# A change to a kernel

A Trainium2 kernel in Tile for eight cores. Each change is traced through the code before it is run; then its result is given, and at the end why.

## The reference

~~~python
import numpy as np
import jax
import jax.numpy as jnp
def _softmax(x, axis=-1):
    return jax.nn.softmax(x, axis=axis)
def _gelu(x):
    return jax.nn.gelu(x, approximate=True)
def _silu(x):
    return jax.nn.silu(x)
def _sigmoid(x):
    return jax.nn.sigmoid(x)
def _layernorm(x, axis=-1, eps=1e-05):
    m = jnp.mean(x, axis=axis, keepdims=True)
    v = jnp.var(x, axis=axis, keepdims=True)
    return (x - m) / jnp.sqrt(v + eps)
def _scatter_add(tgt, idx, src, axis=0):
    return tgt.at[idx].add(src)
def _segment_sum(src, seg, n):
    return jax.ops.segment_sum(src, seg, n)
kernel_name = 'mk_adj_preln_d1_adj_r2_b7f4cd'
def setup_float32(seed: int=0):
    np.random.seed(seed)
    _w = jnp.asarray
    def _rec_inputs():
        import jax
        import jax.numpy as jnp
        _gk = jax.random.key(0)
        x = -0.0005207 + 1.001 * jax.random.normal(jax.random.fold_in(_gk, 1), (4096, 128), jnp.float32)
        _a = jax.random.bernoulli(jax.random.fold_in(_gk, 2), 0.00195312, (4096, 4096))
        _a = jnp.logical_or(_a, jnp.swapaxes(_a, -1, -2))
        _a = jnp.logical_or(_a, jnp.eye(4096, dtype=bool))
        _af = _a.astype(jnp.float32)
        adj = _af
        return (x, adj)
    x, adj = _rec_inputs()
    def _L0_gnn_setup():
        import jax, jax.numpy as jnp
        import numpy as np
        N = 4096
        EMB = 128
        EDGE_P = 0.004
        LN_EPS = 1e-05
        def _layernorm(h, g, b):
            mu = jnp.mean(h, axis=-1, keepdims=True)
            var = jnp.mean(jnp.square(h - mu), axis=-1, keepdims=True)
            return (h - mu) * jax.lax.rsqrt(var + LN_EPS) * g + b
        key = jax.random.key(0)
        ks = jax.random.split(key, 10)
        x = jax.random.normal(ks[0], (N, EMB), dtype=jnp.float32)
        adj = (jax.random.uniform(ks[1], (N, N)) < EDGE_P).astype(jnp.float32)
        adj = jnp.fill_diagonal(adj, 1.0, inplace=False)
        s = 1.0 / np.sqrt(EMB)
        W1 = jax.random.normal(ks[2], (EMB, EMB), dtype=jnp.float32) * s
        b1 = jax.random.normal(ks[3], (EMB,), dtype=jnp.float32) * s
        W2 = jax.random.normal(ks[4], (EMB, EMB), dtype=jnp.float32) * s
        b2 = jax.random.normal(ks[5], (EMB,), dtype=jnp.float32) * s
        W3 = jax.random.normal(ks[6], (EMB, EMB), dtype=jnp.float32) * s
        b3 = jax.random.normal(ks[7], (EMB,), dtype=jnp.float32) * s
        ones = jnp.ones((EMB,), jnp.float32)
        zeros = jnp.zeros((EMB,), jnp.float32)
        return {'x': x, 'adj': adj, 'W1': W1, 'b1': b1, 'W2': W2, 'b2': b2, 'W3': W3, 'b3': b3, 'g1': ones, 'be1': zeros, 'g2': ones, 'be2': zeros, 'g3': ones, 'be3': zeros}
    _L0_gnn_all = _L0_gnn_setup()
    _L0_gnn_in = {k: v for k, v in _L0_gnn_all.items() if k in ('W1', 'b1', 'W2', 'b2', 'W3', 'b3', 'g1', 'be1', 'g2', 'be2', 'g3', 'be3')}
    del _L0_gnn_all
    return {'x': x, 'adj': adj, 'L0_gnn_W1': _L0_gnn_in['W1'], 'L0_gnn_b1': _L0_gnn_in['b1'], 'L0_gnn_W2': _L0_gnn_in['W2'], 'L0_gnn_b2': _L0_gnn_in['b2'], 'L0_gnn_W3': _L0_gnn_in['W3'], 'L0_gnn_b3': _L0_gnn_in['b3'], 'L0_gnn_g1': _L0_gnn_in['g1'], 'L0_gnn_be1': _L0_gnn_in['be1'], 'L0_gnn_g2': _L0_gnn_in['g2'], 'L0_gnn_be2': _L0_gnn_in['be2'], 'L0_gnn_g3': _L0_gnn_in['g3'], 'L0_gnn_be3': _L0_gnn_in['be3']}
def reference_float32(x, adj, L0_gnn_W1, L0_gnn_b1, L0_gnn_W2, L0_gnn_b2, L0_gnn_W3, L0_gnn_b3, L0_gnn_g1, L0_gnn_be1, L0_gnn_g2, L0_gnn_be2, L0_gnn_g3, L0_gnn_be3):
    import jax
    import jax.numpy as jnp
    def _L0_gnn_ref(x, adj, W1, b1, W2, b2, W3, b3, g1, be1, g2, be2, g3, be3):
        import jax, jax.numpy as jnp
        import numpy as np
        N = 4096
        EMB = 128
        EDGE_P = 0.004
        LN_EPS = 1e-05
        def _layernorm(h, g, b):
            mu = jnp.mean(h, axis=-1, keepdims=True)
            var = jnp.mean(jnp.square(h - mu), axis=-1, keepdims=True)
            return (h - mu) * jax.lax.rsqrt(var + LN_EPS) * g + b
        dinv = jnp.sum(adj, axis=-1) ** (-0.5)
        A = adj * dinv[:, None] * dinv[None, :]
        h1 = x @ W1 + b1
        n1 = _layernorm(jax.nn.relu(A @ h1) + h1, g1, be1)
        h2 = n1 @ W2 + b2
        n2 = _layernorm(jax.nn.relu(A @ h2) + n1, g2, be2)
        h3 = n2 @ W3 + b3
        n3 = _layernorm(jax.nn.relu(A @ h3) + n2, g3, be3)
        return n3
    h = jnp.maximum(_layernorm(x, axis=-1), 0.0)
    x = x + _L0_gnn_ref(h, adj, L0_gnn_W1, L0_gnn_b1, L0_gnn_W2, L0_gnn_b2, L0_gnn_W3, L0_gnn_b3, L0_gnn_g1, L0_gnn_be1, L0_gnn_g2, L0_gnn_be2, L0_gnn_g3, L0_gnn_be3)
    return x
_drawn_inputs = setup_float32
def setup_float32(seed=0):
    import zlib
    import numpy as np
    out = dict(_drawn_inputs(seed))
    spreads = {'L0_gnn_g1': (1.0, 0.2),
     'L0_gnn_be1': (0.0, 0.1),
     'L0_gnn_g2': (1.0, 0.2),
     'L0_gnn_be2': (0.0, 0.1),
     'L0_gnn_g3': (1.0, 0.2),
     'L0_gnn_be3': (0.0, 0.1)}
    factors = {}
    for name, (base, spread) in spreads.items():
        noise = np.random.default_rng([zlib.crc32(name.encode()), seed]).standard_normal(out[name].shape)
        drawn = base * np.exp(spread * noise) if base else spread * noise
        out[name] = jnp.asarray(drawn.astype(out[name].dtype))
    for name, factor in factors.items():
        out[name] = (out[name] * factor).astype(out[name].dtype)
    return out
def setup_inputs():
    return {k: jnp.asarray(v).astype(jnp.bfloat16) for k, v in setup_float32(0).items()}
def reference(**inputs):
    out = reference_float32(**{k: v.astype(jnp.float32) for k, v in inputs.items()})
    return jax.tree.map(lambda v: v.astype(jnp.bfloat16), out)
~~~

## The kernel

This version passes the check below.

~~~python
import concourse.bass as bass
import concourse.tile as tile
from concourse import mybir
F32 = mybir.dt.float32
BF16 = mybir.dt.bfloat16
ALU = mybir.AluOpType
ACTF = mybir.ActivationFunctionType
R = 8
NB = 4
E = 128
EPS = 1e-5
GROUPS = [list(range(8))]
ON_PE = range(6)
ACT_EVAC = (0, 2, 4, 6, 8, 10, 12, 14)
ENGINES = {mybir.EngineType.PE, mybir.EngineType.DVE, mybir.EngineType.Activation, mybir.EngineType.Pool,
           mybir.EngineType.SP}
CORES = ("core_a", "core_b", "hbm")
def input_shard_spec():
    return {"x": (CORES, None), "adj": (CORES, None)}
def kernel(tc, ins, outs):
    nc = tc.nc
    P = "L0_gnn_"
    ins = {k: (v[:] if len(v.shape) == 1 else v[:, :]) for k, v in ins.items()}
    out = outs[0][:, :]
    adj_v = ins["adj"].rearrange("(b p) c -> b p c", b=NB)
    x_v = ins["x"].rearrange("(b p) e -> p b e", b=NB)
    x_4 = ins["x"].rearrange("(p j) e -> p j e", j=4)
    with tc.sbuf_pool(name="sb", bufs=1) as sb, \
         tc.sbuf_pool(name="adjp", bufs=16) as adjp, \
         tc.psum_pool(name="pst", bufs=3) as pst, \
         tc.psum_pool(name="psa", bufs=1) as psa, \
         tc.psum_pool(name="psm", bufs=1) as psm:
        def S(shape, dt, name):
            return sb.tile(shape, dt, name=name)
        adj_sb = [None] * 16
        junk = S([128, 1024], BF16, "junk")
        junka = S([128, 1024], BF16, "junka")
        part = S([128, 17], F32, "part")
        x_sb = S([128, NB, E], BF16, "x_sb")
        hold = S([128, 1], BF16, "hold")
        xf = S([128, 4, E], BF16, "xf")
        W = [S([128, E], BF16, f"w{l}") for l in range(3)]
        bb = [S([128, E], BF16, f"bb{l}") for l in range(3)]
        gcol = [S([128, 1], BF16, f"gc{l}") for l in range(2)]
        bcol = [S([128, 1], BF16, f"bc{l}") for l in range(2)]
        grow = [S([128, E], BF16, f"gr{l}") for l in range(3)]
        brow = [S([128, E], BF16, f"br{l}") for l in range(3)]
        def row(name):
            return ins[P + name].unsqueeze(0).to_broadcast([128, E])
        def col(name):
            return ins[P + name].unsqueeze(1)
        recv = [[S([128, R, E], BF16, f"rv{l}_{b}") for b in range(NB)] for l in range(3)]
        fin = [S([64, R, 2, E], BF16, f"fin{b}") for b in range(NB)]
        shared = [t[:] for r_ in recv for t in r_] + [t[:] for t in fin]
        ov = out.rearrange("(r b p q) e -> b p r q e", r=R, b=NB, q=2)
        adjT = [S([128, R * NB, 128], BF16, f"adjT{b}") for b in range(NB)]
        deg4, sqd4, dinv4, epsd4, epsdd4 = [S([128, NB], F32, n) for n in ("deg", "sqd", "dinv", "epsd", "epsdd")]
        deg, sqd, dinv, epsd, epsd2 = [[t[:, b:b + 1] for b in range(NB)] for t in (deg4, sqd4, dinv4, epsd4, epsdd4)]
        res = [None] * NB
        bd = [[None] * NB, [None] * NB]
        bed = [[None] * NB, [None] * NB]
        xo = [None] * NB
        Wf, bf = [None, None], [None, None]
        def lhs(a, r, b):
            return adjT[a][:, NB * r + b, :]
        with tc.collective(replica_groups=GROUPS, shared_outs=shared, sems=17) as cc, \
             tc.manual_schedule(engines=ENGINES):
            def exchange(dst, src, k):
                inc = cc.remote_dma_broadcast_einops(
                    dst, src, remote_sem=cc.sems[k], repeat="R p f -> S p R f")
                cc.wait_inc(cc.sems[k], inc, acquire=[dst])
            wz = S([128, 512], BF16, "wz")
            nc.vector.memset(wz[:], 0.0)
            wp = psa.tile([128, 512], F32, name="wp", tag="acc2")
            def warm_pe(n):
                for _ in range(n):
                    nc.tensor.matmul(wp[:], lhsT=wz[:, :128], rhs=wz[:], start=True, stop=True)
            idb = S([128, 128], BF16, "idb")
            nc.gpsimd.memset(idb[:], 0.0)
            nc.gpsimd.affine_select(out=idb[:], in_=idb[:], compare_op=ALU.not_equal, fill=1.0,
                                    base=0, pattern=[[-1, 128]], channel_multiplier=1)
            b1r = S([128, E], BF16, "b1r")
            nc.gpsimd.memset(b1r[:], 0.0)
            oner = S([128, 128], BF16, "oner")
            nc.gpsimd.memset(oner[:], 1.0)
            ones = S([128, 1], BF16, "ones")
            nc.vector.memset(ones[:], 1.0)
            mhalf = S([128, 1], F32, "mhalf")
            nc.vector.memset(mhalf[:], -0.5)
            epsc = S([128, 1], F32, "epsc")
            nc.vector.memset(epsc[:], EPS)
            def load(k, after=None):
                adj_sb[k] = adjp.tile([128, 1024], BF16, name="adj", tag="adj")
                n = 2 if k == 15 else 1
                for h in range(n):
                    w = 1024 // n
                    c0 = k % 4 * 1024 + h * w
                    d = nc.sync.dma_start(out=adj_sb[k][:, h * w:h * w + w], in_=adj_v[k // 4, :, c0:c0 + w])
                    if after is not None:
                        tc.add_manual_dep(d.ins, after.ins.name,
                                          mybir.DependencyInfo(mybir.DependencyClass.Sync, mybir.DependencyReason.DATA),
                                          reason="load behind the broadcast")
                        after = None
            def late_loads():
                for l in range(2):
                    nc.sync.dma_start(out=W[l + 1][:], in_=ins[P + f"W{l+2}"])
                    nc.sync.dma_start(out=gcol[l][:], in_=col(f"g{l+1}"))
                    nc.sync.dma_start(out=bcol[l][:], in_=col(f"be{l+1}"))
                    nc.sync.dma_start(out=bb[l + 1][:], in_=row(f"b{l+2}"))
                for l in range(3):
                    nc.sync.dma_start(out=grow[l][:], in_=row(f"g{l+1}"))
                    nc.sync.dma_start(out=brow[l][:], in_=row(f"be{l+1}"))
                nc.sync.dma_start(out=x_sb[:], in_=x_v)
            warm = S([128, 1], F32, "warm")
            nc.scalar.activation(warm[:], epsc[:], ACTF.Sqrt)
            h0 = S([128, NB, E], BF16, "h0")
            h0t = S([128, 128 * NB], BF16, "h0t")
            st0 = S([128, NB, 6], F32, "st0")
            mv0 = S([128, NB, 2], F32, "mv0")
            rs0 = S([128, NB], F32, "rs0")
            nm0 = S([128, 1], F32, "nm0")
            def l0_stats():
                for b in range(NB):
                    nc.vector.bn_stats(st0[:, b, :], xf[:, b, :])
                for b in range(NB):
                    nc.vector.bn_aggr(mv0[:, b, :], st0[:, b, :])
            def l0_sqrt():
                nc.scalar.activation(rs0[:], mv0[:, :, 1], ACTF.Sqrt, bias=epsc[:])
            def l0_norm():
                nc.vector.reciprocal(rs0[:], rs0[:])
                nc.vector.scalar_tensor_tensor(nm0[:], mv0[:, 3, 0:1], -1.0, rs0[:, 3:4], op0=ALU.mult, op1=ALU.mult)
                for b in range(3):
                    eng = nc.vector if b < 2 else nc.gpsimd
                    eng.tensor_scalar(h0[:, b, :], xf[:, b, :], mv0[:, b, 0:1], rs0[:, b:b + 1],
                                      op0=ALU.subtract, op1=ALU.mult)
            def l0_norm3():
                nc.scalar.activation(h0[:, 3, :], xf[:, 3, :], ACTF.Identity, bias=nm0[:], scale=rs0[:, 3:4])
            def l0_t():
                pt = psa.tile([128, NB, 128], BF16, name="l0t", tag="acc0")
                for b in range(NB):
                    nc.tensor.transpose(pt[:, b, :], h0[:, b, :], idb[:])
                nc.vector.tensor_scalar(h0t[:].rearrange("k (p j) -> k j p", j=4), pt[:], 0.0, None, op0=ALU.max)
            h1 = [None] * NB
            def l0_mm():
                pm = psa.tile([128, NB, E], F32, name="l0m", tag="acc3")
                for b in range(NB):
                    nc.tensor.matmul(pm[:, b, :], lhsT=oner[:], rhs=b1r[:], start=True, stop=False)
                    nc.tensor.matmul(pm[:, b, :], lhsT=h0t[:, 128 * b:128 * b + 128], rhs=W[0][:], start=False, stop=True)
                    h1[b] = pm[:, b, :]
            cen = S([128, 128], BF16, "cen")
            G, bcb = [None, None], [None, None]
            def fold_prep(l):
                gcf = S([128, 1], F32, f"gcf{l}")
                nc.vector.tensor_copy(gcf[:], gcol[l][:])
                bcb[l] = S([128, 128], BF16, f"bcb{l}")
                nc.vector.tensor_copy(bcb[l][:], bcol[l][:].to_broadcast([128, 128]))
                G[l] = S([128, E], BF16, f"G{l}")
                nc.vector.tensor_scalar(G[l][:], W[l + 1][:], gcf[:], None, op0=ALU.mult)
            def fold(l):
                pm = pst.tile([128, 2, E], F32, name="pmf", tag="u")
                nc.tensor.matmul(pm[:, 0, :], lhsT=cen[:], rhs=G[l][:], start=True, stop=True)
                nc.tensor.matmul(pm[:, 1, :], lhsT=bcb[l][:], rhs=W[l + 1][:], start=True, stop=True)
                Wf[l] = S([128, E], BF16, f"wf{l}")
                nc.scalar.copy(Wf[l][:], pm[:, 0, :])
                bf[l] = S([128, E], F32, f"bf{l}")
                nc.vector.tensor_tensor(bf[l][:], pm[:, 1, :], bb[l + 1][:], op=ALU.add)
            def mk_bd(l, b):
                bd[l][b] = S([128, E], F32, f"bd{l}_{b}")
                if l:
                    nc.scalar.mul(bd[l][b][:], bf[l][:], dinv[b])
                else:
                    nc.gpsimd.tensor_scalar(bd[l][b][:], bf[l][:], dinv[b], None, op0=ALU.mult)
            def mk_bed(l, b):
                bed[l][b] = S([128, E], F32, f"bed{l}_{b}")
                nc.gpsimd.tensor_scalar(bed[l][b][:], brow[l][:], sqd[b], None, op0=ALU.mult)
            def mk_xo(b):
                xo[b] = S([128, E], F32, f"xo{b}")
                nc.gpsimd.tensor_tensor(xo[b][:], x_sb[:, b, :], brow[2][:], op=ALU.add)
            def rsum(eng, k, lo=0, hi=1024, slot=None):
                acc_ = part[:, k:k + 1] if slot is None else part[:, slot:slot + 1]
                if eng is nc.scalar:
                    nc.scalar.activation(junka[:, lo:hi], adj_sb[k][:, lo:hi], ACTF.Copy, accum_out=acc_)
                else:
                    nc.vector.tensor_scalar(junk[:, lo:hi], adj_sb[k][:, lo:hi], 1.0, 0.0, op0=ALU.mult, op1=ALU.add,
                                            accum_out=acc_)
            def padd(i, j):
                nc.vector.tensor_tensor(part[:, i:i + 1], part[:, i:i + 1], part[:, j:j + 1], op=ALU.add)
            def trans(k):
                b, c = divmod(k, 4)
                pt = pst.tile([128, 8, 128], BF16, name="ptr", tag="u")
                for g in range(8):
                    nc.tensor.transpose(pt[:, g, :], adj_sb[k][:, 128 * g:128 * g + 128], idb[:])
                dst = adjT[b][:, 8 * c:8 * c + 8, :]
                return lambda: (nc.scalar.copy if k in ACT_EVAC else nc.vector.tensor_copy)(dst, pt[:])
            pr = psm.tile([128, NB], F32, name="pr")
            def rows(k):
                b, c = divmod(k, 4)
                mine = [j for j in ON_PE if j // 4 == b]
                for g in range(8 * c, 8 * c + 8):
                    nc.tensor.matmul(pr[:, b:b + 1], lhsT=adjT[b][:, g, :], rhs=ones[:],
                                     start=(k == mine[0] and g == 8 * c), stop=(k == mine[-1] and g == 8 * c + 7))
            def degree(b, u, v, w):
                if u is None:
                    nc.vector.tensor_copy(deg[b], w)
                else:
                    nc.vector.scalar_tensor_tensor(deg[b], u, v, w, op0=ALU.add, op1=ALU.add)
                if b < 3:
                    nc.gpsimd.tensor_tensor(dinv[b], deg[b], mhalf[:], op=ALU.pow)
                else:
                    nc.scalar.activation(sqd4[:], deg4[:], ACTF.Sqrt)
                    nc.vector.reciprocal(dinv[b], sqd[b])
            def send0(b):
                hs = S([128, E], BF16, f"hs0_{b}")
                i = nc.vector.tensor_scalar(hs[:], h1[b], dinv[b], None, op0=ALU.mult)
                if b == 1:
                    nc.gpsimd.tensor_copy(hold[:], adj_sb[11][:, 0:1])
                exchange(recv[0][b][:], hs[:], b)
                return i
            def make_layer(l):
                acc = [None] * NB
                def agg(a, b, rs=range(R)):
                    if b == 0 and rs[0] == 0:
                        acc[a] = psa.tile([128, E], F32, name=f"acc{a}", tag=f"acc{a}")
                    for r in rs:
                        nc.tensor.matmul(acc[a][:], lhsT=lhs(a, r, b), rhs=recv[l][b][:, r, :],
                                         start=(b == 0 and r == 0), stop=(b == NB - 1 and r == R - 1))
                return acc, agg
            warm_pe(6)
            nc.gpsimd.tensor_scalar(cen[:], idb[:], 1.0 / E, None, op0=ALU.subtract)
            def p(k):
                return part[:, k:k + 1]
            for k in range(10):
                load(k)
                if k == 1:
                    nc.sync.dma_start(out=xf[:], in_=x_4)
                elif k == 4:
                    nc.sync.dma_start(out=W[0][:], in_=ins[P + "W1"])
                    nc.sync.dma_start(out=b1r[0:1, :], in_=ins[P + "b1"].unsqueeze(0))
            l0_stats()
            acc, agg = make_layer(0)
            trans(0)()
            l0_sqrt()
            trans(1)()
            l0_norm()
            trans(2)()
            l0_norm3()
            rows(0)
            trans(3)()
            rows(1)
            trans(4)()
            rows(2)
            l0_t()
            rows(3)
            evac = trans(5)
            degree(0, None, None, pr[:, 0:1])
            evac()
            l0_mm()
            s0 = send0(0)
            load(10, s0)
            for k in range(11, 16):
                load(k)
            late_loads()
            rsum(nc.scalar, 6)
            trans(6)()
            rows(4)
            rsum(nc.vector, 7)
            evac = trans(7)
            rows(5)
            degree(1, pr[:, 1:2], p(6), p(7))
            evac()
            send0(1)
            rsum(nc.scalar, 8)
            trans(8)()
            rsum(nc.vector, 9)
            trans(9)()
            padd(8, 9)
            agg(0, 0)
            agg(1, 0)
            rsum(nc.vector, 10)
            trans(10)()
            rsum(nc.vector, 11)
            evac = trans(11)
            degree(2, p(10), p(8), p(11))
            evac()
            rsum(nc.scalar, 12)
            trans(12)()
            send0(2)
            rsum(nc.vector, 13)
            evac13 = trans(13)
            agg(2, 0)
            rsum(nc.vector, 14)
            nc.vector.scalar_tensor_tensor(p(12), p(12), p(13), p(14), op0=ALU.add, op1=ALU.add)
            rsum(nc.scalar, 15, 0, 512)
            rsum(nc.vector, 15, 512, 1024, 16)
            evac14 = trans(14)
            evac15 = trans(15)
            degree(3, p(16), p(12), p(15))
            send0(3)
            evac14()
            evac13()
            fold_prep(0)
            evac15()
            nc.vector.tensor_scalar(epsd4[:], deg4[:], EPS, None, op0=ALU.mult)
            nc.vector.tensor_tensor(epsdd4[:], deg4[:], epsd4[:], op=ALU.mult)
            for b in (3, 0, 1, 2):
                res[b] = S([128, E], F32, f"res0_{b}")
                nc.scalar.mul(res[b][:], h1[b], sqd[b])
            for b in (1, 2):
                for a in range(3):
                    agg(a, b)
            fold(0)
            def epi_y(l, a, acc):
                y[a] = S([128, E], F32 if l == 2 else BF16, f"y{l}_{a}")
                nc.vector.scalar_tensor_tensor(y[a][:], acc[a][:], 0.0, res[a][:], op0=ALU.max, op1=ALU.add)
            def epi_stats(l, a):
                st = S([128, 6], F32, f"st{l+1}_{a}")
                mv[a] = S([128, 2], F32, f"mv{l+1}_{a}")
                rp[a] = S([128, 1], F32, f"rp{l}_{a}")
                nc.vector.bn_stats(st[:], y[a][:])
                return lambda: nc.vector.bn_aggr(mv[a][:], st[:])
            def epi_t(l, a):
                yt[a] = S([128, 128], BF16, f"yt{l}_{a}")
                pt = pst.tile([128, 128], BF16, name="pt", tag="u")
                nc.tensor.transpose(pt[:], y[a][:], idb[:])
                nc.scalar.copy(yt[a][:], pt[:])
                nc.scalar.activation(rp[a][:], mv[a][:, 1:2], ACTF.Sqrt, bias=epsd2[a], scale=deg[a])
            def epi_rcp(a):
                nc.vector.reciprocal(rp[a][:], rp[a][:])
            def epi_mm(l, a):
                pm = pst.tile([128, E], F32, name="pm", tag="u")
                nc.tensor.matmul(pm[:], lhsT=yt[a][:], rhs=Wf[l][:], start=True, stop=True)
                hs = S([128, E], BF16, f"hs{l+1}_{a}")
                nc.vector.scalar_tensor_tensor(hs[:], pm[:], rp[a][:], bd[l][a][:], op0=ALU.mult, op1=ALU.add)
                exchange(recv[l + 1][a][:], hs[:], (l + 1) * NB + a)
            def epi_res(l, a):
                ds = S([128, 1], F32, f"ds{l}_{a}")
                nc.vector.tensor_scalar(ds[:], deg[a], rp[a][:], None, op0=ALU.mult)
                nm = S([128, 1], F32, f"nm{l}_{a}")
                nc.vector.tensor_scalar(nm[:], mv[a][:, 0:1], ds[:], -1.0, op0=ALU.mult, op1=ALU.mult)
                u = S([128, E], F32, f"u{l}_{a}")
                nc.scalar.activation(u[:], y[a][:], ACTF.Identity, bias=nm[:], scale=ds[:])
                t = S([128, E], F32, f"t{l}_{a}")
                nc.gpsimd.tensor_tensor(t[:], u[:], grow[l][:], op=ALU.mult)
                res[a] = S([128, E], F32, f"res{l+1}_{a}")
                nc.gpsimd.tensor_tensor(res[a][:], t[:], bed[l][a][:], op=ALU.add)
            def out_sqrt(a):
                nc.scalar.activation(rp[a][:], mv[a][:, 1:2], ACTF.Sqrt, bias=epsd[a])
            t2 = [S([128, E], F32, f"t2_{a}") for a in range(NB)]
            def out_t(a):
                nc.vector.scalar_tensor_tensor(t2[a][:], y[a][:], mv[a][:, 0:1], grow[2][:],
                                               op0=ALU.subtract, op1=ALU.mult)
            def out_o(a):
                o = S([128, E], BF16, f"o_{a}")
                nc.vector.scalar_tensor_tensor(o[:], t2[a][:], rp[a][:], xo[a][:], op0=ALU.mult, op1=ALU.add)
                n = 2 if a == NB - 1 else 1
                w = 64 // n
                for h in range(n):
                    k = 3 * NB + a + h
                    dst = fin[a][w * h:w * h + w, :, :, :]
                    inc = 0
                    for q in range(2):
                        inc += cc.remote_dma_broadcast_einops(
                            dst[:, :, q, :], o[2 * w * h + q:2 * w * (h + 1):2, :],
                            remote_sem=cc.sems[k], repeat="R p f -> S p R f")
                    cc.wait_inc(cc.sems[k], inc, acquire=[dst])
                    nc.sync.dma_start(out=ov[a, w * h:w * h + w], in_=dst)
            y, mv, rp, yt = [None] * NB, [None] * NB, [None] * NB, [None] * NB
            EXTRA = {1: ((3, 0),), 2: ((3, 1),), 3: ((3, 2),)}
            for l in range(2):
                if l:
                    acc, agg = make_layer(l)
                    for b in (0, 1):
                        for a in range(NB):
                            agg(a, b)
                            if b == 0:
                                if a == 0:
                                    epi_t(0, NB - 1)
                                elif a == 2:
                                    fold(1)
                                elif a == 1:
                                    epi_rcp(NB - 1)
                                    epi_mm(0, NB - 1)
                            if b == 1:
                                epi_res(l - 1, a)
                if l:
                    for b in range(NB):
                        mk_bd(l, b)
                    for b in range(NB):
                        mk_bed(l, b)
                for a in range(NB):
                    if l:
                        agg(a, 2)
                    else:
                        for u in EXTRA.get(a, ()):
                            agg(*u)
                    if a:
                        epi_t(l, a - 1)
                    agg(a, 3)
                    epi_y(l, a, acc)
                    if a:
                        epi_rcp(a - 1)
                    aggr = epi_stats(l, a)
                    if l == 0 and a == 0:
                        for b in range(NB):
                            mk_bd(0, b)
                        for b in range(NB):
                            mk_bed(0, b)
                    if a:
                        epi_mm(l, a - 1)
                    aggr()
                    if l == 0 and a == 3:
                        fold_prep(1)
                for b in range(NB):
                    if l:
                        mk_xo(b)
            acc, agg = make_layer(2)
            agg(0, 0)
            epi_t(1, NB - 1)
            agg(1, 0)
            epi_rcp(NB - 1)
            epi_mm(1, NB - 1)
            for a in range(NB):
                epi_res(1, a)
            agg(0, 1)
            agg(1, 1)
            agg(2, 0, range(3))
            agg(0, 2)
            agg(1, 2)
            agg(0, 3)
            epi_y(2, 0, acc)
            g0 = epi_stats(2, 0)
            agg(1, 3)
            g0()
            out_sqrt(0)
            epi_y(2, 1, acc)
            out_t(0)
            epi_rcp(0)
            g1 = epi_stats(2, 1)
            out_o(0)
            g1()
            out_sqrt(1)
            out_t(1)
            epi_rcp(1)
            out_o(1)
            for a in (2, 3):
                for b in range(NB):
                    agg(a, b, range(3 if a == 2 and b == 0 else 0, R))
                epi_y(2, a, acc)
                epi_stats(2, a)()
                out_sqrt(a)
                out_t(a)
                epi_rcp(a)
                out_o(a)
~~~

## The check

Each version is built for the chip and then run in the instruction-level simulator with its race detector on. The run must end, and the outputs must be finite and agree with the reference within bounds. A version can fail by a data race, a semaphore race, a deadlock, NaN or inf, wrong values, a read of memory that it has not written, or a refusal by the build. The simulator fills memory that was never written with NaN and refuses most reads of bytes that still belong to an earlier tile. Tile gives a tile its slot at its first write; tiles of one tag take their slots in the order in which the code first writes them, while other ready work may be reordered; a deadlock over slots is found when the kernel is built. The race detector takes semaphore waits and drains, with what follows from them, as order. Queue order serves between TensorE's matmuls and transposes, except in the row-tile case below; on another engine it does not order a compute instruction's write after an earlier compute instruction's read, whatever the distance. It also counts as data races, when nothing orders them, two engines on one PSUM bank and 32-partition quadrant, reads included; two matmuls from different row tiles of one tiling mode into one bank and quadrant; and two Pool instructions in which different Q7 cores both read or both write the same 16 partitions, the cores being counted from each operand's start partition. A wait on an engine's compute instruction covers its earlier compute instructions. Most reads of SBUF or PSUM bytes last written under another tensor's name are refused, padding included.

## Change 1, to the kernel above

~~~diff
--- before.py
+++ after.py
@@ -1,6 +1,8 @@
 import concourse.bass as bass
 import concourse.tile as tile
 from concourse import mybir
+from concourse.libnrt import PhysicalAddress, get_dma_mask_from_physical
+from concourse.replica_groups import logical_to_physical_core_id
 F32 = mybir.dt.float32
 BF16 = mybir.dt.bfloat16
 ALU = mybir.AluOpType
@@ -27,6 +29,7 @@
     x_4 = ins["x"].rearrange("(p j) e -> p j e", j=4)
     with tc.sbuf_pool(name="sb", bufs=1) as sb, \
          tc.sbuf_pool(name="adjp", bufs=16) as adjp, \
+         tc.tile_pool(name="dp", bufs=1, space=bass.MemoryType.DRAM) as dp, \
          tc.psum_pool(name="pst", bufs=3) as pst, \
          tc.psum_pool(name="psa", bufs=1) as psa, \
          tc.psum_pool(name="psm", bufs=1) as psm:
@@ -50,9 +53,9 @@
         def col(name):
             return ins[P + name].unsqueeze(1)
         recv = [[S([128, R, E], BF16, f"rv{l}_{b}") for b in range(NB)] for l in range(3)]
-        fin = [S([64, R, 2, E], BF16, f"fin{b}") for b in range(NB)]
+        fin = [dp.tile([R, 128, E], BF16, name=f"fin{b}") for b in range(NB)]
         shared = [t[:] for r_ in recv for t in r_] + [t[:] for t in fin]
-        ov = out.rearrange("(r b p q) e -> b p r q e", r=R, b=NB, q=2)
+        ov = out.rearrange("(r b p) e -> b r (p e)", r=R, b=NB)
         adjT = [S([128, R * NB, 128], BF16, f"adjT{b}") for b in range(NB)]
         deg4, sqd4, dinv4, epsd4, epsdd4 = [S([128, NB], F32, n) for n in ("deg", "sqd", "dinv", "epsd", "epsdd")]
         deg, sqd, dinv, epsd, epsd2 = [[t[:, b:b + 1] for b in range(NB)] for t in (deg4, sqd4, dinv4, epsd4, epsdd4)]
@@ -63,8 +66,8 @@
         Wf, bf = [None, None], [None, None]
         def lhs(a, r, b):
             return adjT[a][:, NB * r + b, :]
-        with tc.collective(replica_groups=GROUPS, shared_outs=shared, sems=17) as cc, \
-             tc.manual_schedule(engines=ENGINES):
+        with tc.collective(replica_groups=GROUPS, shared_outs=shared, sems=16) as cc:
+         with tc.manual_schedule(engines=ENGINES):
             def exchange(dst, src, k):
                 inc = cc.remote_dma_broadcast_einops(
                     dst, src, remote_sem=cc.sems[k], repeat="R p f -> S p R f")
@@ -352,18 +355,8 @@
             def out_o(a):
                 o = S([128, E], BF16, f"o_{a}")
                 nc.vector.scalar_tensor_tensor(o[:], t2[a][:], rp[a][:], xo[a][:], op0=ALU.mult, op1=ALU.add)
-                n = 2 if a == NB - 1 else 1
-                w = 64 // n
-                for h in range(n):
-                    k = 3 * NB + a + h
-                    dst = fin[a][w * h:w * h + w, :, :, :]
-                    inc = 0
-                    for q in range(2):
-                        inc += cc.remote_dma_broadcast_einops(
-                            dst[:, :, q, :], o[2 * w * h + q:2 * w * (h + 1):2, :],
-                            remote_sem=cc.sems[k], repeat="R p f -> S p R f")
-                    cc.wait_inc(cc.sems[k], inc, acquire=[dst])
-                    nc.sync.dma_start(out=ov[a, w * h:w * h + w], in_=dst)
+                ob[a] = o
+            ob = [None] * NB
             y, mv, rp, yt = [None] * NB, [None] * NB, [None] * NB, [None] * NB
             EXTRA = {1: ((3, 0),), 2: ((3, 1),), 3: ((3, 2),)}
             for l in range(2):
@@ -451,3 +444,17 @@
                 out_t(a)
                 epi_rcp(a)
                 out_o(a)
+         home = {}
+         for arm in tc.SwitchCoreId([mybir.EngineType.Pool], n=128):
+             rank = arm.logical % R
+             chip = [logical_to_physical_core_id(arm.logical - rank + r) for r in range(R)]
+             to = PhysicalAddress.from_phys(chip[0])
+             for a in range(NB):
+                 cc.remote_dma(fin[a][rank], ob[a][:], remote_sem=cc.sems[3 * NB + a], pid=to.pnc,
+                               routing_id=arm.pa.rid, dma_engine_mask=get_dma_mask_from_physical(arm.pa.phys, chip[0]))
+             if rank == 0:
+                 inc = sum(get_dma_mask_from_physical(c, chip[0]).bit_count() for c in chip)
+                 for a in range(NB):
+                     cc.wait_inc(cc.sems[3 * NB + a], inc, acquire=[fin[a][:]])
+         for a in range(NB):
+             nc.sync.dma_start(out=ov[a], in_=fin[a][:].rearrange("r p e -> r (p e)"))
~~~

### Trace

1. The hunks, in order:
   - Imports: `PhysicalAddress`, `get_dma_mask_from_physical`, `logical_to_physical_core_id`.
   - Pools: a DRAM pool `dp`, bufs=1.
   - `fin`: four SBUF tiles `[64, R, 2, E]` become four DRAM tiles `[8, 128, 128]` bf16, still in `shared`; `ov` becomes `"b r (p e)"`.
   - Collective: `sems=17` becomes 16, and `manual_schedule` is nested, so it can close before the collective does.
   - `out_o`: the broadcast, the wait and the store go; the tile is kept in `ob[a]`.
   - Tail: a 128-arm switch on Pool with four `remote_dma` per arm, four waits in arms of rank 0, then four stores on SP on every core.

2. Space. Each old `fin` tile took 8·2·128·2 = 4096 B per partition, so four of them free 16 KiB of SBUF. A new one is 8·128·128·2 = 262144 B of DRAM, 1 MiB for four. The default tag comes from the name, and the names `fin0` to `fin3` differ. The four `o_{a}` tiles existed already, each under its own name in `sb`. SBUF only shrinks.

3. Semaphore indices. Layer 0 sends use `k` = b = 0..3. `epi_mm(l, a)` uses `(l + 1) * NB + a`: 4..7 for l=0 and 8..11 for l=1. The old output used 12, 13, 14 and, for a=3, 15 and 16. The new one uses `3 * NB + a` = 12..15. The largest is 15, so 16 semaphores cover it. No index is shared between two exchanges, so an increment for one phase cannot meet another's wait.

4. Shapes and indices of the store. `out` has 4096 rows; `(r b p)` with r=8, b=4 gives p=128. Row r·512 + b·128 + p agrees with the input blocks `"(b p) e -> p b e"` of a core's 512 rows. `ov[a]` is `[8, 16384]`, and `fin[a]` rearranged is `[8, 16384]`. A sender writes `fin[a][rank]`, `[128, 128]`, from `ob[a]`, `[128, 128]`. For rank 0, a=0 that is output rows 0..127; for rank 3, a=2, rows 1792..1919; for rank 7, a=3, rows 3968..4095. The old parity split through q is gone on both sides. Layout is right wherever all eight slabs are filled.

5. Operand legality. The source `ob[a]` is SBUF and the destination is DRAM; no PSUM is involved. The Trainium skill's DMA page has no rule against an HBM destination for a plain copy. Both dtypes are bf16, so no cast is asked for. The SP stores are DRAM to DRAM, also bf16, with contiguous 32768 B rows. The outermost count of 8 may limit the store to few DMA engines, which costs time only.

6. Are the `o` tiles complete before they are sent? VectorE writes `o` in `out_o(0)` to `out_o(3)`, all traced before the switch. The arms read them as `ob[a][:]` and Tile tracks that read, so the Pool block waits for VectorE. `ob = [None] * NB` runs after the definition of `out_o` and before its first call, so all four entries hold tiles at the switch. That question closes on those two lines.

7. Who receives? `rank = arm.logical % R`. On logical core 0: rank 0, `chip` = physical cores of 0..7, `to` = core 0. On logical 3: rank 3, `arm.logical - rank` = 0, `to` is core 0 again. On logical 7: rank 7, `to` core 0. Every one of the eight cores sends four slabs to core 0 and none to any other core. The old lines used `remote_dma_broadcast_einops` with `repeat="R p f -> S p R f"`, which delivered to all cores; that delivery is removed.

8. Count on core 0. `inc` sums the bits of the masks from each of the eight `chip` members to `chip[0]`, and each sender passes the matching mask. Senders and waiter evaluate the same function with the same arguments: for rank 3, `arm.pa.phys` should be `chip[3]`. The wait therefore asks for all eight senders' increments on each of 12..15. How `remote_dma` turns a mask into increments is not printed. The visible pairing is consistent.

9. Order on core 0. `cc.wait_inc(..., acquire=[fin[a][:]])` sits on Pool in the rank-0 arm, ahead of the SP stores in program order. Tile has a tracked access on `fin[a]` there, and the store reads the same tile, so SP is made to wait for the block. The stores on core 0 read slabs 0..7, all landed.

10. Now cores 1 to 7. In the arm for logical 3 the code runs four sends and skips `if rank == 0:`, so it waits for no slab to arrive. Then comes `for a in range(NB): nc.sync.dma_start(out=ov[a], in_=fin[a][:]...)`, which lies at the level of the `for arm` loop's outside, after it, under no condition on rank. So core 3 reads its own `fin[0]` to `fin[3]`, 1 MiB in all. Who wrote those bytes? The only writes to any `fin` in the file are the `remote_dma` calls of step 7, and their `pid=to.pnc` always names core 0. Core 3's copy has no writer, local or remote.

11. Could something else fill them? `shared_outs` lists the tiles, but no line clears or copies into them. `home = {}` is never used. Could the local fin be core 0's memory? `dp.tile` with `space=bass.MemoryType.DRAM` is allocated by each core's kernel, and the remote address by `pid` is what would be needless if all cores shared one tile. So on seven cores the store reads never-written DRAM, which the simulator holds as NaN. Core 7, last, does the same.

12. Does that count? It does so in any schedule, since no write exists to be early or late. The check fails a read of memory that the version has not written, and asks for finite outputs. Only a check confined to core 0's output and blind to such reads elsewhere would let it through; no printed line says which cores' outputs are compared.

13. Weighing: core 0's gather looks sound in layout, count and order, and slots and semaphores fit. The certain fault is the unconditional store on cores 1 to 7 from `fin` that nobody wrote. Forecast: a read of never-written memory, with NaN in those outputs as its consequence. The doubt is whether only core 0's result is examined.

Verdict before the run: it reads memory that it has not written, or goes out of bounds (chance of passing: 40 in 100).

### Result

The version produced NaN or inf.

~~~text
concourse.bass_interp.WorkerFailure: Worker process crashed during simulation: 2 (exit code 1), 3 (exit code 1), 4 (exit code 1), 5 (exit code 1), 6 (exit code 1), 7 (exit code 1), 8 (exit code 1)
Worker 2 raised bass_rust.NonfiniteError: fin0_145 has 131072 nan elements, 100%
(The other workers' errors are in this exception's `raised`, and on stderr.)
~~~

## Trying a fix

Steps 10 and 11 found it. `fin0_145` is `fin[0]`: 8·128·128 = 131072 elements, all NaN. The seven listed workers, 2 to 8, match the seven cores without a writer. Each stores all of `out`, so `remote_dma` must fill every core's `fin`.

~~~diff
--- before.py
+++ after.py
@@ -449,12 +449,12 @@
              rank = arm.logical % R
              chip = [logical_to_physical_core_id(arm.logical - rank + r) for r in range(R)]
-             to = PhysicalAddress.from_phys(chip[0])
              for a in range(NB):
-                 cc.remote_dma(fin[a][rank], ob[a][:], remote_sem=cc.sems[3 * NB + a], pid=to.pnc,
-                               routing_id=arm.pa.rid, dma_engine_mask=get_dma_mask_from_physical(arm.pa.phys, chip[0]))
-             if rank == 0:
-                 inc = sum(get_dma_mask_from_physical(c, chip[0]).bit_count() for c in chip)
-                 for a in range(NB):
-                     cc.wait_inc(cc.sems[3 * NB + a], inc, acquire=[fin[a][:]])
+                 for peer in chip:
+                     to = PhysicalAddress.from_phys(peer)
+                     cc.remote_dma(fin[a][rank], ob[a][:], remote_sem=cc.sems[3 * NB + a], pid=to.pnc,
+                                   routing_id=arm.pa.rid, dma_engine_mask=get_dma_mask_from_physical(arm.pa.phys, peer))
+             inc = sum(get_dma_mask_from_physical(c, chip[rank]).bit_count() for c in chip)
+             for a in range(NB):
+                 cc.wait_inc(cc.sems[3 * NB + a], inc, acquire=[fin[a][:]])
          for a in range(NB):
              nc.sync.dma_start(out=ov[a], in_=fin[a][:].rearrange("r p e -> r (p e)"))
~~~

Every core now receives eight slabs per `fin` tile, and every arm announces its own mask total before the store that reads them. Space and the 16 semaphores stay the same. Sends per arm rise from 4 to 32, over 128 arms. The main risks are that mask totals differ between arms, so that the padding at the join matters, and that `remote_dma` has rules for addresses or engines on the new routes. Chance of passing: 62 in 100.

The patched version passed the check.

The run confirms that filling `fin` on all eight cores closes the unwritten reads; the patched version was not run on a chip. It cures the fault and keeps the DRAM tiles and the switch, but gives up the gather to core 0: sends per arm rise from 4 to 32. "`remote_dma` must fill every core's `fin`" is too strong: keeping the stores off cores 1 to 7 would also remove the reads.

## Why change 1 failed

The deciding rule, that the simulator fills never-written memory with NaN, comes from the check's description; the missing writer comes from the code. A count wait alone cannot help, since no data is addressed to those seven cores. In the kernel before the change, the `repeat=` broadcast filled `fin` on every core.

On a chip those cores would copy leftover bytes into `out`. Not run there.

The trace in hindsight. The forecast named the right fault, though the check recorded it as NaN or inf and not as the unwritten read of the verdict. Steps 7 and 10 decided it: one receiver, eight unconditional stores.

Step 9 is false in "sits on Pool in the rank-0 arm, ahead of the SP stores": `cc.wait_inc` by default executes nothing and holds no engine. Core 0's store waits because it reads the buffer in `acquire=` and, after the join, waits for the largest count over the arms.

The doubt of steps 12 and 13 did not save the version: the seven workers fail while simulating, so the reads count even if only core 0's output is compared. Step 8 left the increments of `remote_dma` unprinted; the patched version forms `inc` from the same masks for each receiver, and that pairing works in the simulator.

To carry over. When an all-to-all broadcast becomes a gather to one core, check that every core that later reads the buffer has had the bytes it reads written; a read after the join also runs on cores that received nothing.
